# A change to a kernel

A Trainium2 kernel in raw Bass. Each change is traced through the code before it is run; then its result is given, and at the end why.

## The inputs

From the reference program:

~~~python
kernel_name = 'mk_gnn_resnorm_d4_gnn_r8_c5d5e4'
~~~

The reference program's inputs, by name, type and shape:

~~~text
x: float32 [6250, 128]
src: int32 [100000]
dst: int32 [100000]
edge_attr_32: float32 [100000, 32]
edge_type_8: int32 [100000]
L0_gnn_qW: float32 [128, 128]
L0_gnn_qb: float32 [128]
L0_gnn_kW: float32 [128, 128]
L0_gnn_kb: float32 [128]
L0_gnn_vW: float32 [128, 128]
L0_gnn_vb: float32 [128]
L0_gnn_eW: float32 [32, 8]
L0_gnn_eb: float32 [8]
L0_gnn_oW: float32 [128, 128]
L0_gnn_ob: float32 [128]
L0_gnn_ln1_g: float32 [128]
L0_gnn_ln1_b: float32 [128]
L0_gnn_f1W: float32 [128, 512]
L0_gnn_f1b: float32 [512]
L0_gnn_lnf_g: float32 [512]
L0_gnn_lnf_b: float32 [512]
L0_gnn_f2W: float32 [512, 128]
L0_gnn_f2b: float32 [128]
L0_gnn_ln2_g: float32 [128]
L0_gnn_ln2_b: float32 [128]
L2_gnn_W1: float32 [128, 128]
L2_gnn_a_src1: float32 [4, 32]
L2_gnn_a_dst1: float32 [4, 32]
L2_gnn_b1: float32 [128]
L2_gnn_W2: float32 [128, 128]
L2_gnn_a_src2: float32 [1, 128]
L2_gnn_a_dst2: float32 [1, 128]
L2_gnn_b2: float32 [128]
L3_gnn_weight: float32 [8, 128, 128]
L3_gnn_root: float32 [128, 128]
L3_gnn_bias: float32 [128]
~~~

## The kernel

This version passes the check below. Parts that the changes do not touch are left out, as marked.

~~~python
from contextlib import ExitStack, contextmanager
import concourse.bass as bass
from concourse import mybir
from concourse.alu_op_type import AluOpType as ALU
ACT = mybir.ActivationFunctionType
AX = mybir.AxisListType.X
F32 = mybir.dt.float32
BF16 = mybir.dt.bfloat16
I32 = mybir.dt.int32
ENG = mybir.EngineType
P = 128
N, E, D, FFN, EDIM, NREL = 6250, 100000, 128, 512, 32, 8
# ... lines 13 to 18 left out
U = 4
NCH = -(-((E + TILES * (P - 1)) // P) // (2 * U)) * (2 * U)
NG = NCH // U
RING = 4
# ... lines 23 to 43 left out
def after(eng, sem, value):
    if isinstance(value, int) and value <= 0:
        return
    eng.wait_ge(sem, value)
def apart(eng, sem, value):
    if isinstance(value, int) and value <= 0:
        return
    eng.wait_ge(sem, value)
    eng.nop(nofuse=True)
# ... lines 53 to 61 left out
def within(step, n=NG):
    return not isinstance(step, int) or step < n
# ... lines 64 to 76 left out
    return act.activation(to, to, ACT.Relu, bias=m.ones[:, 0:1], scale=-1.0)
# ... lines 78 to 170 left out
def build_records(nc, m, A, sem):
# ... lines 172 to 174 left out
    s_tr, s_trc, s_bias, s_rec = sem("attr_turned"), sem("attr_turned_copied"), sem("bias_made"), sem("record_made")
# ... lines 176 to 178 left out
    with ExitStack() as ctx:
        def sb(name, shape, dt=F32):
            return ctx.enter_context(nc.sbuf_tensor(name, shape, dt))
# ... lines 182 to 217 left out
                def turn(r, k, i):
                    pe.wait_ge(s_attr[k], i * 16 + 16)
                    for q in range(4):
                        last = pe.transpose(m.ps_t[:, k, q * P:q * P + EP], attr[:, k, q * P:(q + 1) * P],
                                            m.ident[0:EP, 0:EP])
                    last.then_inc(s_tr, 1)
                    pe.wait_ge(s_trc, r + 1)
                    after(pe, s_rec, r - 1)
                    for q in range(4):
                        last = pe.matmul(m.ps_k[0:EP, k, q * EDIM:(q + 1) * EDIM], attr_t[:, k, q, 0:EP],
                                         m.edge_w[:, :], start=True, stop=True)
                    last.then_inc(s_bias, 1)
# ... lines 230 to 232 left out
                def copy(r, k, i):
                    after(act, s_bias, r - 1)
                    act.wait_ge(s_tr, r + 1)
                    act.copy(attr_t[:, k, :, 0:EP], m.ps_t[:, k, :].rearrange("p (q e) -> p q e", q=4)[:, :, 0:EP]
                             ).then_inc(s_trc, 1)
# ... lines 238 to 282 left out
def plan_chunks(nc, m, A, sem, meanwhile):
# ... lines 284 to 291 left out
    half = NCH // 2
    with ExitStack() as ctx:
        def sb(name, shape, dt=F32):
            return ctx.enter_context(nc.sbuf_tensor(name, shape, dt))
        cnt, cnt_i, nch = sb("cnt", [TILES, 1]), sb("cnt_i", [TILES, 1], I32), sb("nch", [TILES, 1])
        slack, last = sb("slack", [TILES, 1]), sb("last_chunk", [TILES, 1])
# ... lines 298 to 593 left out
        pool.indirect_dma_start(m.adj_dram, bass.IndirectOffsetOnAxis(ap=m.t_idx[:, c:c + 1], axis=0),
                                m.t_val[:, c:c + 1], None).then_inc(m.s_scatter, 16)
def allocate(nc, ctx):
    def sb(name, shape, dt=F32):
        return ctx.enter_context(nc.sbuf_tensor(name, shape, dt))
    m = Core()
    m.ident, m.ones, m.upto = sb("ident", [P, P]), sb("ones", [P, P]), sb("upto", [P, TILES])
# ... lines 601 to 613 left out
    m.X = sb("X", [P, NT, D])
# ... lines 615 to 618 left out
    m.dst_slot, m.etype, m.chunk_cut = sb("dst_slot", [P, NCH]), sb("etype", [P, NCH]), sb("chunk_cut", [P, NCH])
    m.src_idx, m.rel_idx = sb("src_idx", [P, NCH], I32), sb("rel_idx", [P, NCH], I32)
    m.is_last = sb("is_last", [P, NCH])
# ... lines 622 to 624 left out
    m.node_ramp_i, m.node_ramp = sb("node_ramp_i", [P, P], I32), sb("node_ramp", [P, P])
# ... lines 626 to 628 left out
    m.ps_t = ctx.enter_context(nc.psum_tensor("ps_t", [P, 2, 512], F32))
    m.ps_k = ctx.enter_context(nc.psum_tensor("ps_k", [P, 2, 512], F32))
    m.ps_o = ctx.enter_context(nc.psum_tensor("ps_o", [P, 2, 2, 512], F32))
# ... lines 632 to 644 left out
    m.ident_h = sb("ident_h", [P, P], BF16)
# ... lines 646 to 651 left out
def edge_buffers(nc, ctx, m):
    def sb(name, shape, dt=F32):
        return ctx.enter_context(nc.sbuf_tensor(name, shape, dt))
# ... lines 655 to 657 left out
    m.R = sb("R", [P, NCH, RECW])
    m.scratch = m.acc[:, :, :].rearrange("p t w -> p (t w)")
def project(nc, sem, m, tag, prepare, weight, width, finish, table=None, table_width=0, ends=None):
    s_in, s_tr, s_trc = sem(tag + "_staged"), sem(tag + "_turned"), sem(tag + "_turned_copied")
# ... lines 662 to 665 left out
    with ExitStack() as ctx:
        staged = ctx.enter_context(nc.sbuf_tensor(tag + "_in", [P, 2, D], F32))
        rows_t = ctx.enter_context(nc.sbuf_tensor(tag + "_t", [P, 2, D], F32))
        out = ctx.enter_context(nc.sbuf_tensor(tag + "_o", [P, 2, width], F32))
        with nc.Block() as block:
# ... lines 671 to 698 left out
            def _(pe):
                def body(t, k, i):
# ... lines 701 to 707 left out
                    last.then_inc(s_mm, 1)
                in_pairs(pe, NT, body)
            @block.scalar
            def _(act):
                def body(t, k, i):
                    act.wait_ge(s_tr, t + 1)
                    after(act, s_mm, t - 1)
                    act.copy(rows_t[:, k, :], m.ps_t[:, k, 0:P]).then_inc(s_trc, 1)
# ... lines 716 to 733 left out
def project_rows(nc, sem, m, tag, prepare, weight, finish, scatter=0):
    B = 5
    s_in, s_tr, s_trc = sem(tag + "_staged"), sem(tag + "_turned"), sem(tag + "_turned_copied")
    s_mm, s_out = sem(tag + "_product"), sem(tag + "_out")
    turned = [m.ps_t, m.ps_k]
    with ExitStack() as ctx:
        staged = ctx.enter_context(nc.sbuf_tensor(tag + "_in", [P, 2, B, D], F32))
        rows_t = ctx.enter_context(nc.sbuf_tensor(tag + "_t", [P, 2, B, P], F32))
        with nc.Block() as block:
# ... lines 743 to 762 left out
            def _(pe):
                def body(i, k, _):
# ... lines 765 to 768 left out
                    last.then_inc(s_tr, 1)
                    pe.wait_ge(s_trc, i + 1)
# ... lines 771 to 774 left out
                    last.then_inc(s_mm, 1)
                in_rounds(NT // B, 2, body)
            @block.scalar
            def _(act):
                def body(i, k, _):
# ... lines 780 to 782 left out
                    act.copy(rows_t[:, k, 4, :], turned[k][:, 1, 0:P]).then_inc(s_trc, 1)
                in_rounds(NT // B, 2, body)
def layer_norm(nc, sem, m, tag, rows, gain=None, shift=None, add=None, scatter=(0, 0)):
    s_var, s_rstd = sem(tag + "_variance"), sem(tag + "_rstd")
    with ExitStack() as ctx:
        def sb(name, shape):
            return ctx.enter_context(nc.sbuf_tensor(tag + name, shape, F32))
# ... lines 790 to 828 left out
def score_pass(nc, sem, m, tag, table, width, heads):
# ... lines 830 to 832 left out
    s_tr, s_trc, s_ex = sem(tag + "_turned"), sem(tag + "_turned_copied"), sem(tag + "_spread")
    s_used = sem(tag + "_used")
    s_st, s_st_tr, s_run, s_back = (sem(tag + n) for n in ("_scores_staged", "_scores_turned", "_run", "_run_back"))
    s_flag, s_sent = sem(tag + "_flagged"), sem(tag + "_sent")
    G = RING * U
    rows, w = G * heads, heads + 1
    HOTS = 2 * RING
    last_round = NG // RING - 1
    with ExitStack() as ctx:
        def sb(name, shape, dt=F32):
            return ctx.enter_context(nc.sbuf_tensor(tag + name, shape, dt))
        got = sb("_got", [P, RING, U, width])
        hot = m.scratch[:, 0:HOTS * U * P].rearrange("p (s u n) -> p s u n", s=HOTS, u=U)
        hot_t = sb("_hot_t", [P, 2, U, P])
        dots = sb("_dots", [P, U, heads])
        value, last = sb("_value", [P, G, heads]), sb("_last", [P, G, heads])
        cut, run = sb("_cut", [rows, P]), sb("_run", [rows, P])
        sent, present, found = sb("_sent", [P, 2, G, w]), sb("_present", [P, G]), sb("_found", [P, G, heads])
        tops = m.scratch[:, HOTS * U * P:HOTS * U * P + U * NT * heads].rearrange("p (u t h) -> p u t h", u=U, t=NT)
        scores_t, scores_back = m.ps_o[0:rows, 0, 0, 0:2 * P], m.ps_o[:, 0, 1, 0:rows]
# ... lines 853 to 857 left out
        with nc.Block() as block:
# ... lines 859 to 869 left out
            def _(sp):
                def fill(t):
                    sp.dma_start(m.adj[bass.ds(t * P, P), 0:AROW].rearrange("p (a c) -> p a c", a=14),
                                 m.zeros[:, :].unsqueeze(1).broadcast_to([P, 14, AROW // 14])).then_inc(s_fill, 16)
# ... lines 874 to 890 left out
            def _(pe):
                def turn_scores(r):
# ... lines 893 to 895 left out
                    pe.transpose(scores_t[:, P:2 * P], last[:, :, :].rearrange("p g h -> p (g h)"), m.ident[:, :]
                                 ).then_inc(s_st_tr, 1)
                def turn_back(r):
                    apart(pe, s_run, r + 1)
                    apart(pe, s_flag, r)
                    pe.transpose(scores_back, run[:, :], m.ident[0:rows, 0:rows]).then_inc(s_back, 1)
                def send(r, k, q):
                    if q == 0:
                        apart(pe, s_flag, r + 1)
                    for u in range(U):
                        c = q * U + u
                        mm = pe.matmul(m.ps_o[:, 1, k, c * w:(c + 1) * w], hot[:, k * RING + q, u, :], sent[:, k, c, :],
                                       start=True, stop=True)
                    mm.then_inc(s_sent, 1)
                def turn(j, s8):
                    pe.wait_ge(s_oh, j + 1)
                    for u in range(U):
                        mm = pe.transpose(m.ps_t[:, s8 % 2, u * P:(u + 1) * P], hot[:, s8, u, :], m.ident[:, :])
                    mm.then_inc(s_tr, 1)
                def body(j, s8, i):
# ... lines 916 to 918 left out
                    pe.wait_ge(s_trc, j + 1)
                    for u in range(U):
                        mm = pe.matmul(m.ps_k[:, k, u * D:(u + 1) * D], hot_t[:, k, u, :],
                                       m.own[:, bass.ds(tiles[u], 1), :], start=True, stop=True)
                    mm.then_inc(s_ex, 1)
# ... lines 924 to 941 left out
            def _(act):
                def stage_scores(r):
                    act.wait_ge(s_used, r * RING + RING)
# ... lines 945 to 947 left out
                    act.copy(last[:, :, :], m.is_last[:, here].unsqueeze(2).broadcast_to([P, G, heads])
                             ).then_inc(s_st, 1)
# ... lines 950 to 957 left out
                def copy(j, k):
                    act.wait_ge(s_tr, j + 1)
                    after(act, s_ex, j - 1)
                    act.copy(hot_t[:, k, :, :], m.ps_t[:, k, :].rearrange("p (u e) -> p u e", u=U)).then_inc(s_trc, 1)
                def stage_one_hot(j, s8):
                    after(act, s_sent, j - 7)
                    one_hot_act(act, m, hot[:, s8, :, :], j).then_inc(s_oh, 1)
# ... lines 965 to 970 left out
            def _(dve):
                def score(j, s8, i, meanwhile):
# ... lines 973 to 983 left out
                    dve.drain().then_inc(s_used, 1)
                    return tiles
                def scan(r):
                    dve.wait_ge(s_st_tr, r + 1)
# ... lines 988 to 998 left out
                def find(r, k):
                    dve.wait_ge(s_sent, r * RING + RING)
# ... lines 1001 to 1013 left out
                def twin(j, s8, i):
                    dve.wait_ge(s_keys[s8 % 2], i * (16 * HOTS // 2) + 16 * (s8 // 2 + 1))
                    for u in range(3):
                        c, half = bass.ds(j * 3 + (EARLY + u), 1), s8 % 2 + u
# ... lines 1018 to 1051 left out
def value_pass(nc, sem, m, tag, heads, scatter):
    s_oh, s_rows = sem(tag + "_one_hot"), [sem(f"{tag}_rows{k}") for k in range(2)]
    s_tr, s_trc, s_ex = sem(tag + "_turned"), sem(tag + "_turned_copied"), sem(tag + "_spread")
    s_d, s_p, s_wr = sem(tag + "_differences"), sem(tag + "_weights"), sem(tag + "_weighted")
    s_sum, s_acc = sem(tag + "_summed"), sem(tag + "_added")
    W = D + heads + NREL
    span = heads
    with ExitStack() as ctx:
        def sb(name, shape):
            return ctx.enter_context(nc.sbuf_tensor(tag + name, shape, F32))
        hot = sb("_hot", [P, RING, U, P])
        hot_t = ctx.enter_context(nc.sbuf_tensor(tag + "_hot_t", [P, 2, U, P], BF16))
        parts = ctx.enter_context(nc.sbuf_tensor(tag + "_parts", [P, 3, NT, span], BF16))
# ... lines 1065 to 1067 left out
        weighted = sb("_weighted", [P, 2, U, W])
# ... lines 1069 to 1080 left out
        with nc.Block() as block:
# ... lines 1082 to 1091 left out
            def _(pe):
                def total(j, s):
                    k = s % 2
                    pe.wait_ge(s_wr, j + 1)
                    after(pe, s_acc, j - 1)
                    for u in range(U):
                        last = pe.matmul(m.ps_o[:, k, u // 2, (u % 2) * W:(u % 2 + 1) * W], hot[:, s, u, :],
                                         weighted[:, k, u, :], start=True, stop=True)
                    last.then_inc(s_sum, 1)
                def body(j, s, i):
                    k = s % 2
                    pe.wait_ge(s_oh, j + 1)
                    for u in range(U):
                        last = pe.transpose(m.ps_t[:, k, u * P:(u + 1) * P], hot[:, s, u, :], m.ident[:, :])
                    last.then_inc(s_tr, 1)
# ... lines 1107 to 1109 left out
                    pe.wait_ge(s_trc, j + 1)
                    after(pe, s_d, j - 1)
                    for u in range(U):
                        for part in range(3):
                            last = pe.matmul(m.ps_k[:, k, u * span:(u + 1) * span], hot_t[:, k, u, :],
                                             parts[:, part, bass.ds(tiles[u], 1), :], start=(part == 0), stop=(part == 2))
                    last.then_inc(s_ex, 1)
# ... lines 1117 to 1120 left out
            def _(act):
                def copy(j, k):
                    act.wait_ge(s_tr, j + 1)
                    after(act, s_ex, j - 1)
                    act.copy(hot_t[:, k, :, :], m.ps_t[:, k, :].rearrange("p (u e) -> p u e", u=U)).then_inc(s_trc, 1)
                def body(j, s, i):
# ... lines 1127 to 1131 left out
                    act.activation(weighted[:, k, :, D:D + heads], diff[:, k, :, :], ACT.Exp).then_inc(s_p, 1)
                    if within(j + 3):
                        stage(j + 3, (s + 3) % RING)
                def stage(j, s):
                    after(act, s_sum, j - 3)
                    one_hot_act(act, m, hot[:, s, :, :], j).then_inc(s_oh, 1)
# ... lines 1138 to 1142 left out
            def _(dve):
                def add(j, k):
                    tiles = tiles_of_chunks(nc, m, ENG.DVE, j)
                    dve.wait_ge(s_sum, j + 1)
# ... lines 1147 to 1160 left out
                def differences(j, s):
                    k = s % 2
                    dve.wait_ge(s_ex, j + 1)
                    spread = m.ps_k[:, k, 0:U * span].rearrange("p (u h) -> p u h", u=U)
                    dve.tensor_tensor(diff[:, k, :, :], m.R[:, cols(j), R_BIAS:R_BIAS + heads], spread[:, :, 0:heads],
                                      ALU.subtract)
                def body(j, s, i):
# ... lines 1168 to 1172 left out
                    dve.drain().then_inc(s_wr, 1)
                    if within(j + 1):
                        dve.sem_inc(s_d, 1)
                    if began(j - 2):
                        dve.sem_inc(s_acc, 1)
# ... lines 1178 to 1184 left out
def relation_pass(nc, sem, m, tag, table):
    HOTS = 4
    s_oh, s_tr, s_trc, s_ex, s_w = (sem(tag + n) for n in ("_one_hot", "_turned", "_turned_copied", "_spread", "_weights"))
    s_hw, s_sum, s_acc = (sem(tag + n) for n in ("_weighted", "_summed", "_added"))
    s_gather, base = m.s_gather, list(m.gathered)
    with ExitStack() as ctx:
        def sb(name, shape, dt=F32):
            return ctx.enter_context(nc.sbuf_tensor(tag + name, shape, dt))
        got, hot, hot_t = sb("_got", [P, RING, U, D]), sb("_hot", [P, HOTS, U, P]), sb("_hot_t", [P, 2, U, P])
        hot_w, kind = sb("_hot_w", [P, 2, U, P]), sb("_kind", [P, U, NREL])
        weights = sb("_weights", [P, 2, U])
        with nc.Block() as block:
# ... lines 1197 to 1206 left out
            def _(pe):
                def turn(j, s):
                    pe.wait_ge(s_oh, j + 1)
                    after(pe, s_trc, j - 1)
                    for u in range(U):
                        mm = pe.transpose(m.ps_t[:, s % 2, u * P:(u + 1) * P], hot[:, s % HOTS, u, :], m.ident[:, :])
                    mm.then_inc(s_tr, 1)
                def spread(j, s):
                    tiles = tiles_of_chunks(nc, m, ENG.PE, j)
                    pe.wait_ge(s_trc, j + 1)
                    after(pe, s_w, j - 1)
                    for u in range(U):
                        mm = pe.matmul(m.ps_k[:, s % 2, u * NREL:(u + 1) * NREL], hot_t[:, s % 2, u, :],
                                       m.top[:, bass.ds(tiles[u], 1), H0:2 * H0], start=True, stop=True)
                    mm.then_inc(s_ex, 1)
                def body(j, s, i):
# ... lines 1223 to 1230 left out
                    for u in range(U):
                        last = pe.matmul(m.ps_o[:, k, 0, u * D:(u + 1) * D], hot_w[:, k, u, :], got[:, s, u, :],
                                         start=True, stop=True)
                    last.then_inc(s_sum, 1)
# ... lines 1235 to 1239 left out
            def _(act):
                def copy(j, s):
                    act.wait_ge(s_tr, j + 1)
                    after(act, s_ex, j - 1)
                    act.copy(hot_t[:, s % 2, :, :], m.ps_t[:, s % 2, :].rearrange("p (u e) -> p u e", u=U)).then_inc(s_trc, 1)
                def body(j, s, i):
# ... lines 1246 to 1249 left out
                    for u in range(U):
                        last = act.mul(hot_w[:, s % 2, u, :], hot[:, s % HOTS, u, :], weights[:, s % 2, u:u + 1])
                    last.then_inc(s_hw, 1)
# ... lines 1253 to 1256 left out
            def _(dve):
                def stage_one_hot(j, s):
                    after(dve, s_hw, j - HOTS + 1)
                    one_hot(dve, m, hot[:, s % HOTS, :, :], cols(j), U).then_inc(s_oh, 1)
# ... lines 1261 to 1270 left out
                def body(j, s, i):
# ... lines 1272 to 1276 left out
                    dve.wait_ge(s_sum, j + 1)
# ... lines 1278 to 1281 left out
                    dve.sem_inc(s_acc, 1)
# ... lines 1283 to 1287 left out
def feed_forward(nc, sem, m, rows, out):
    B = 5
    s_in, s_tr, s_trc, s_h = sem("ff_staged"), sem("ff_turned"), sem("ff_turned_copied"), sem("ff_hidden")
# ... lines 1291 to 1294 left out
    with ExitStack() as ctx:
        def sb(name, shape):
            return ctx.enter_context(nc.sbuf_tensor("ff_" + name, shape, F32))
        x = sb("x", [P, 2, B, D])
        product, product_last = m.ps_k[:, 1, :].rearrange("p (b d) -> p b d", b=4), m.ps_t[:, 1, P:P + D]
# ... lines 1300 to 1303 left out
        with nc.Block() as block:
# ... lines 1305 to 1355 left out
            def _(pe):
                def second(i):
                    pe.wait_ge(s_gtc, i * C + C)
                    after(pe, s_out, i)
                    for b in range(B):
                        for c in range(C):
                            mm = pe.matmul(product[:, b, :] if b < 4 else product_last, hid_t[:, c, b, :],
                                           m.w_f2[:, c, :], start=(c == 0), stop=(c == C - 1))
                    mm.then_inc(s_y, 1)
                def body(i, k, _):
                    pe.wait_ge(s_in, i + 1)
                    for b in range(B):
                        mm = pe.transpose(m.ps_t[:, b // 4, (b % 4) * P:(b % 4 + 1) * P], x[:, k, b, :], m.ident[:, :])
                    mm.then_inc(s_tr, 1)
                    pe.wait_ge(s_trc, i * 2 + 2)
# ... lines 1371 to 1376 left out
                    for c in range(C):
                        for b in range(B):
                            to = banks[c][:, b * P:(b + 1) * P] if b < 4 else banks[4][:, c * P:(c + 1) * P]
                            mm = pe.transpose(to, hid[:, b, c * P:(c + 1) * P], m.ident[:, :])
                        mm.then_inc(s_gt, 1)
# ... lines 1382 to 1384 left out
            def _(act):
                with act.Fori(0, NT // B) as i:
                    act.wait_ge(s_tr, i + 1)
                    act.copy(x_t[:, 0:4, :], m.ps_t[:, 0, :].rearrange("p (b n) -> p b n", b=4)).then_inc(s_trc, 1)
                    act.copy(x_t[:, 4, :], m.ps_t[:, 1, 0:P]).then_inc(s_trc, 1)
                    for c in range(C):
                        act.wait_ge(s_gt, i * C + (c + 1))
                        act.activation(hid_t[:, c, 0:4, :], banks[c].rearrange("p (b n) -> p b n", b=4), ACT.Gelu,
                                       bias=m.b_lnf[:, c:c + 1], scale=m.g_lnf[:, c:c + 1])
                    for c in range(C):
                        act.activation(hid_t[:, c, 4, :], banks[4][:, c * P:(c + 1) * P], ACT.Gelu,
                                       bias=m.b_lnf[:, c:c + 1], scale=m.g_lnf[:, c:c + 1]).then_inc(s_gtc, 1)
# ... lines 1397 to 1450 left out
def appnp_layer(nc, sem, m):
    PARTS, RA, RP, BODY, LOT = 3, 3, 4, 12, 7
    s_mm, s_free, s_hot, s_hp = (sem("hop_" + n) for n in ("product", "bank_free", "extra_hot", "parts"))
# ... lines 1454 to 1456 left out
    with ExitStack() as ctx:
        def sb(name, shape, dt=F32):
            return ctx.enter_context(nc.sbuf_tensor("hop_" + name, shape, dt))
        parts = [sb(f"parts{k}", [P, VT, PARTS, D], BF16) for k in range(2)]
        adj = [sb(f"adj{k}", [P, AROW], BF16) for k in range(RA)]
        hot, ahead = sb("hot", [P, 2, XT, P], BF16), sb("extra_ahead", [P, XT])
        total = sb("total", [P, LOT, D])
# ... lines 1464 to 1475 left out
        with nc.Block() as block:
# ... lines 1477 to 1491 left out
            def _(pe):
                def blocks(at, i, hop, extra):
# ... lines 1494 to 1496 left out
                    for s in range(TILES):
                        last = pe.matmul(bank(at), adj[slot][:, s * P:(s + 1) * P], rows(hop, s),
                                         start=(s == 0), stop=(s == TILES - 1 and extra))
                    return last
                def tile(t, b, i, hop):
# ... lines 1502 to 1504 left out
                    for k in range(XT):
                        last = pe.matmul(bank(at), hot[:, (hop + b) % 2, k, :], rows(hop, TILES + k),
                                         start=False, stop=(k == XT - 1))
                    last.then_inc(s_mm, 1)
# ... lines 1509 to 1515 left out
            def _(dve):
                def split(hop, t, n, of, left):
                    to = [parts[hop % 2][:, bass.ds(t, n), k, :] for k in range(PARTS)]
# ... lines 1519 to 1570 left out
                for hop in range(HOPS):
# ... lines 1572 to 1574 left out
                    for k in range(XT):
                        summed(hop * VT + k, 0)
                        split(hop, TILES + k, 1, total[:, 0:1, :], total[:, 1:2, :])
                    tiles(dve, lambda t, b, i: tile(t, b, i, hop))
    layer_norm(nc, sem, m, "ln_l1", m.X[:, :, :])
def last_of_round(dve, m):
    G, rounds = RING * U, NCH // (RING * U)
    refs, ramp = m.chunk_ref[:, :].rearrange("p (r g) -> p r g", g=G), m.tmp[0:1, 0:G]
    to = refs.bitcast(F32)
    cuts = m.chunk_cut[0:1, :].rearrange("p (r g) -> p r g", g=G)
    dve.tensor_scalar(ramp, m.node_ramp[0:1, 0:G], -float(G - 1), None, ALU.add)
    dve.memset(to, 0.0)
    dve.drain()
    dve.scalar_tensor_tensor(to[:, :, 0:G - 1], cuts[:, :, 1:G], -1.0,
                             ramp[:, 0:G - 1].unsqueeze(1).broadcast_to([1, rounds, G - 1]), ALU.is_lt, ALU.mult)
    dve.drain()
    for g in range(G - 2, -1, -1):
        dve.tensor_tensor(to[:, :, g:g + 1], to[:, :, g:g + 1], to[:, :, g + 1:g + 2], ALU.min)
        dve.drain()
    whole = rounds // 3 * 3
    for k in range(3):
        for a, b, step in ((k, whole, 3), (whole + k, whole + k + 1, 1)):
            if a < min(b, rounds):
                dve.tensor_scalar(refs[:, a:b:step, :], to[:, a:b:step, :], float(G * k + G - 1), None, ALU.add)
def refs_of_chunks(nc, m, engine, chunks, low=0, high=3 * RING * U - 1):
    _, refs = nc.values_load_multi_w_load_instructions(
        m.chunk_ref[0:1, chunks], engines=[engine], min_val=low, max_val=high,
        skip_runtime_bounds_check_because="the table holds places in three rounds of chunks")
    return refs
def split_in_three(dve, parts, of, rest):
    dve.tensor_copy(parts[0], of)
    dve.drain()
    dve.tensor_tensor(rest, of, parts[0], ALU.subtract)
    dve.drain()
    dve.tensor_copy(parts[1], rest)
    dve.drain()
    dve.tensor_tensor(parts[2], rest, parts[1], ALU.subtract)
def in_steps(n, ring, tail, body):
    for j in range(n + tail):
        body(j, j % ring, j // ring)
# ... lines 1615 to 1621 stand in the diff
    s_oh, s_tr, s_trc, s_ex, s_used = (sem(tag + n) for n in ("_one_hot", "_turned", "_turned_copied", "_spread", "_scored"))
    s_st, s_st_tr, s_run, s_back = (sem(tag + n) for n in ("_scores_staged", "_scores_turned", "_run", "_run_back"))
    s_flag, s_sent, s_top, s_fade = (sem(tag + n) for n in ("_flagged", "_sent", "_tops", "_fade"))
    s_nx, s_gap, s_p, s_wr = (sem(tag + n) for n in ("_top_spread", "_gap", "_weights", "_weighted"))
    s_sum, s_acc = ([sem(f"{tag}{n}{h}") for h in range(2)] for n in ("_summed", "_added"))
    s_rows, s_own, s_own_exp = (sem(tag + n) for n in ("_loop_rows", "_loop_gap", "_loop_exp"))
    acc = m.sums[:, 0:NT * heads * W1].rearrange("p (t h c) -> p t h c", t=NT, h=heads)
    rows_acc = m.sums[:, 0:NT * heads * W1].rearrange("p (t c) -> p t c", t=NT)
    with ExitStack() as ctx:
# ... lines 1631 to 1637 stand in the diff
        cut, run = sb("_cut", [rows, P]), sb("_run", [rows, P])
        sent, present, found = sb("_sent", [P, 3, G, w], BF16), sb("_present", [P, G]), sb("_found", [P, heads, G])
        flagged, rest, reached = sb("_flagged", [P, G, heads]), sb("_rest", [P, G, heads]), sb("_reached", [P, U, heads])
        fall, fade = sb("_fall", [P, 3, heads]), sb("_fade", [P, 3, heads])
        gap, drop = sb("_gap", [P, 2, U, heads]), sb("_drop", [P, U, heads])
        weighted = sb("_weighted", [P, 2, U, heads, W1])
        scores_t, scores_back = m.ps_o[0:rows, 1, 0, 0:2 * P], m.ps_o[:, 1, 0, 0:rows]
        results, top_spread = m.ps_o[:, 1, 0, 2 * P:2 * P + G * w], m.ps_o[:, 1, 1, 0:U * 3 * heads]
        def spread(k):
            return m.ps_k[:, k, 0:U * 3 * heads]
        def turned(k):
            return m.ps_t[:, k, 0:U * P // 2].bitcast(BF16)
        def product(u):
            return m.ps_o[:, 0, u // 2, (u % 2) * heads * W1:(u % 2 + 1) * heads * W1]
        with nc.Block() as block:
            @block.gpsimd
            def _(pool):
                for j in range(NG):
                    apart(pool, s_used, j - RING + 1)
                    apart(pool, s_wr, j - STEPS + 1)
                    for u in range(U):
                        c = j * U + u
                        pool.indirect_dma_start(got[:, j % STEPS, u, :], None, table, bass.IndirectOffsetOnAxis(
# ... lines 1661 to 1773 stand in the diff
                held = {}
                def add(j, s, u):
                    tile = bass.ds(held["tiles"][u], 1)
                    if u == 0 and (s - LAG - 3) % RING == 0:
                        k = (s - LAG - 3) // RING % 3
                        for h in range(heads):
                            a = acc[:, tile, h, :]
                            dve.scalar_tensor_tensor(a, a, fade[:, k, h:h + 1], product(u)[:, h * W1:(h + 1) * W1].unsqueeze(1),
                                                     ALU.mult, ALU.add)
                        return
                    a = rows_acc[:, tile, :]
                    dve.tensor_tensor(a, a, product(u).unsqueeze(1), ALU.add)
                def body(j, s, i):
                    q, r, k = s % RING, i * 3 + (s // RING - 1), (s // RING - 1) % 3
                    scoring, adding = within(j), live(j - LAG - 3)
                    comparing, weighing, rounding = live(j - LAG), live(j - LAG - 1), live(r, NR)
                    if adding:
                        if s == 0 or "tiles" not in held:
                            held["tiles"] = tiles_of_chunks(nc, m, ENG.DVE, j - (LAG + 3))
                        dve.wait_ge(s_sum[0], j - LAG - 2)
                        if (s - LAG - 3) % RING == 0:
                            dve.wait_ge(s_fade, i * 3 + ((s - LAG - 3) // RING + 1))
                        add(j, s, 0)
                    if scoring:
                        dve.wait_ge(s_ex, j + 1)
                        dve.wait_ge(s_gather[q], i * (16 * U * 3) + (base[q] + 16 * U * (s // RING + 1)))
                        dve.tensor_reduce(dots[:, 0, :, :], spread(s % 2).rearrange("p (u k h) -> p u h k", u=U, k=3), AX, ALU.add)
                    if q == 0 and rounding:
                        dve.wait_ge(s_st_tr, r + 1)
                        dve.tensor_scalar(cut[:, 1:P], scores_t[:, P:2 * P - 1], -BIG, None, ALU.mult)
                    dve.drain()
                    if adding:
                        add(j, s, 1)
                    if scoring:
                        dve.tensor_tensor(dots[:, 1, :, :], dots[:, 0, :, :], got[:, s, :, D:D + heads], ALU.add)
                    if q == 0 and rounding:
                        dve.tensor_tensor_scan(run[:, :], cut[:, :], scores_t[:, 0:P], -BIG, ALU.add, ALU.max)
                    dve.drain()
                    if adding:
                        dve.sem_inc(s_acc[0], 1)
                    if q == 0 and rounding:
                        dve.sem_inc(s_run, 1)
                    if adding:
                        dve.wait_ge(s_sum[1], j - LAG - 2)
                        add(j, s, 2)
                    if scoring:
                        dve.scalar_tensor_tensor(score[:, s, :, :], dots[:, 1, :, :], 0.2, dots[:, 1, :, :], ALU.mult, ALU.max)
                    if comparing:
                        dve.wait_ge(s_nx, j - LAG + 1)
                        dve.tensor_reduce(reached[:, :, :], top_spread.rearrange("p (u k h) -> p u h k", u=U, k=3), AX, ALU.add)
                    dve.drain()
                    if scoring:
                        dve.sem_inc(s_used, 1)
                    if adding:
                        add(j, s, 3)
                    if comparing:
                        dve.tensor_tensor(gap[:, (s - LAG) % 2, :, :], reached[:, :, :], score[:, (s - LAG) % STEPS, :, :],
                                          ALU.subtract)
                    if weighing:
                        dve.wait_ge(s_p, j - LAG)
                        at = weighted[:, (s - LAG - 1) % 2, :, :, :]
                        dve.tensor_tensor(at[:, :, :, 0:C],
                                          got[:, (s - LAG - 1) % STEPS, :, 0:D].rearrange("p u (h c) -> p u h c", h=heads),
                                          at[:, :, :, C:W1].broadcast_to([P, U, heads, C]), ALU.mult)
                    if s < STEPS - 1 and live(j + 1 - LAG - 3):
                        held["tiles"] = tiles_of_chunks(nc, m, ENG.DVE, j - (LAG + 2))
                    if q == 2 and rounding:
                        held["ref"] = refs_of_chunks(nc, m, ENG.DVE, bass.ds(r * G, 1), k * G, k * G + G - 1)
                    if q == 0 and rounding:
                        dve.wait_ge(s_back, r + 1)
                        flags = m.is_last[:, bass.ds(r * G, G)]
                        dve.tensor_tensor(flagged[:, :, :], scores_back.rearrange("p (g h) -> p g h", g=G),
                                          flags.unsqueeze(2).broadcast_to([P, G, heads]), ALU.mult)
                        dve.tensor_copy(sent[:, k, :, 3 * heads], flags)
                    res = results.rearrange("p (g w) -> p g w", g=G)
                    if q == 2 and rounding:
                        dve.wait_ge(s_sent, r * RING + RING)
                        dve.tensor_scalar(present[:, :], res[:, :, 3 * heads], BIG, -BIG, ALU.mult, ALU.add)
                        dve.tensor_reduce(found[:, :, :], res[:, :, 0:3 * heads].rearrange("p g (k h) -> p h g k", k=3), AX, ALU.add)
                    dve.drain()
                    if comparing:
                        dve.sem_inc(s_gap, 1)
                    if weighing:
                        dve.sem_inc(s_wr, 1)
                    if adding:
                        dve.sem_inc(s_acc[1], 1)
                    if q == 0 and rounding:
                        split_in_three(dve, [sent[:, k, :, n * heads:(n + 1) * heads] for n in range(3)], flagged[:, :, :],
                                       rest[:, :, :])
                        dve.drain().then_inc(s_flag, 1)
                    if q == 2 and rounding:
                        here = bass.ds(r * G, G)
                        dve.tensor_tensor(found[:, :, :], found[:, :, :],
                                          present[:, :].unsqueeze(1).broadcast_to([P, heads, G]), ALU.add)
# ... lines 1868 to 1879 left out
                        dve.drain().then_inc(s_top, 1)
# ... lines 1881 to 2079 left out
~~~

## The check

Each version is built for the chip and then run in the instruction-level simulator with its race detector on. The run must end, and the outputs must be finite and agree with the reference within bounds. A version can fail by a data race, a semaphore race, a deadlock, NaN or inf, wrong values, a read of memory that it has not written, or a refusal by the build. The simulator fills memory that was never written with NaN and refuses most reads of bytes that still belong to an earlier tile.

## Change 1, to the kernel above

~~~diff
--- before.py
+++ after.py
@@ -1615,7 +1615,7 @@
 def live(step, n=NG):
     return began(step) and within(step, n)
 def gat_pass(nc, sem, m, tag, table, heads):
-    STEPS, LAG = 12, 7
+    STEPS, LAG, AHEAD, HOTS, TURNS = 12, 7, 3, 13, 10
     C, G = D // heads, RING * U
     W1, rows, w, NR = D // heads + 1, RING * U * heads, 3 * heads + 1, NG // RING
     s_gather, base = m.s_gather, list(m.gathered)
@@ -1631,7 +1631,8 @@
         def sb(name, shape, dt=F32):
             return ctx.enter_context(nc.sbuf_tensor(tag + name, shape, dt))
         got = sb("_got", [P, STEPS, U, D + 4])
-        hot, hot_h, hot_t = sb("_hot", [P, STEPS, U, P]), sb("_hot_h", [P, STEPS, U, P], BF16), sb("_hot_t", [P, STEPS, U, P], BF16)
+        hot = sb("_hot", [P, HOTS, U, P])
+        hot_h, hot_t = sb("_hot_h", [P, TURNS, U, P], BF16), sb("_hot_t", [P, TURNS, U, P], BF16)
         tops, top_parts = sb("_tops", [P, heads, 1 + NCH]), sb("_top_parts", [P, 3 * heads, 3 * G], BF16)
         score, dots = sb("_score", [P, STEPS, U, heads]), sb("_dots", [P, 2, U, heads])
         value, last = sb("_value", [P, G, heads]), sb("_last", [P, G, heads])
@@ -1661,113 +1662,120 @@
                             ap=m.src_idx[:, c:c + 1], axis=0)).then_inc(s_gather[j % RING], 16)
             @block.tensor
             def _(pe):
-                def turn(j, s):
+                def turn(j):
                     pe.wait_ge(s_oh, j + 1)
                     for u in range(U):
-                        mm = pe.transpose(turned(s % 2)[:, u * P:(u + 1) * P], hot_h[:, s % STEPS, u, :], m.ident_h[:, :])
+                        mm = pe.transpose(turned(j % 2)[:, u * P:(u + 1) * P], hot_h[:, j % TURNS, u, :], m.ident_h[:, :])
                     mm.then_inc(s_tr, 1)
                 def send(r, k, q):
                     pe.wait_ge(s_flag, r + 1)
                     for u in range(U):
                         c = q * U + u
-                        mm = pe.matmul(results[:, c * w:(c + 1) * w], hot_h[:, k * RING + q, u, :], sent[:, k, c, :],
+                        mm = pe.matmul(results[:, c * w:(c + 1) * w], hot_h[:, (r * RING + q) % TURNS, u, :], sent[:, k, c, :],
                                        start=True, stop=True)
                     mm.then_inc(s_sent, 1)
-                def spread_scores(j, s):
+                def spread_scores(j):
                     tiles = tiles_of_chunks(nc, m, ENG.PE, j)
                     pe.wait_ge(s_trc, j + 1)
                     after(pe, s_used, j - 1)
                     for u in range(U):
-                        mm = pe.matmul(spread(s % 2)[:, u * 3 * heads:(u + 1) * 3 * heads], hot_t[:, s % STEPS, u, :],
+                        mm = pe.matmul(spread(j % 2)[:, u * 3 * heads:(u + 1) * 3 * heads], hot_t[:, j % TURNS, u, :],
                                        m.a_d_parts[:, bass.ds(tiles[u], 1), 0:3 * heads], start=True, stop=True)
                     mm.then_inc(s_ex, 1)
-                def spread_tops(j, s, i):
-                    refs = refs_of_chunks(nc, m, ENG.PE, bass.ds((j - (LAG - 1)) * U, U))
-                    pe.wait_ge(s_top, i * 3 + ((s - LAG + 1) // RING + 1))
-                    after(pe, s_gap, j - LAG + 1)
+                def spread_tops(j):
+                    refs = refs_of_chunks(nc, m, ENG.PE, bass.ds(j * U, U))
+                    pe.wait_ge(s_top, j // RING + 1)
+                    after(pe, s_gap, j)
                     for u in range(U):
-                        mm = pe.matmul(top_spread[:, u * 3 * heads:(u + 1) * 3 * heads], hot_t[:, (s - LAG + 1) % STEPS, u, :],
+                        mm = pe.matmul(top_spread[:, u * 3 * heads:(u + 1) * 3 * heads], hot_t[:, j % TURNS, u, :],
                                        top_parts[:, :, bass.ds(refs[u], 1)], start=True, stop=True)
                     mm.then_inc(s_nx, 1)
-                def total(j, s, half):
-                    after(pe, s_acc[half], j - LAG - 2)
+                def total(j, half):
+                    after(pe, s_acc[half], j)
                     for u in (2 * half, 2 * half + 1):
-                        mm = pe.matmul(product(u), hot[:, (s - LAG - 2) % STEPS, u, :],
-                                       weighted[:, (s - LAG) % 2, u, :, :].rearrange("p h c -> p (h c)"), start=True, stop=True)
+                        mm = pe.matmul(product(u), hot[:, j % HOTS, u, :],
+                                       weighted[:, j % 2, u, :, :].rearrange("p h c -> p (h c)"), start=True, stop=True)
                     mm.then_inc(s_sum[half], 1)
+                def turn_round(r):
+                    after(pe, s_top, r)
+                    apart(pe, s_st, r + 1)
+                    pe.transpose(scores_t[:, 0:P], value[:, :, :].rearrange("p g h -> p (g h)"), m.ident[:, :])
+                    pe.transpose(scores_t[:, P:2 * P], last[:, :, :].rearrange("p g h -> p (g h)"), m.ident[:, :]
+                                 ).then_inc(s_st_tr, 1)
                 def body(j, s, i):
-                    q, r, k = s % RING, i * 3 + (s // RING - 1), (s // RING - 1) % 3
-                    rounding, totalling = live(r, NR), live(j - LAG - 2)
-                    if q == 0 and rounding:
-                        after(pe, s_top, r)
-                        apart(pe, s_st, r + 1)
-                        pe.transpose(scores_t[:, 0:P], value[:, :, :].rearrange("p g h -> p (g h)"), m.ident[:, :])
-                        pe.transpose(scores_t[:, P:2 * P], last[:, :, :].rearrange("p g h -> p (g h)"), m.ident[:, :]
-                                     ).then_inc(s_st_tr, 1)
+                    q, r = s % RING, j // RING - 1
+                    rounding, done = live(r, NR), j - LAG - 2
                     if q in (1, 2) and rounding:
-                        send(r, k, 2 * q - 2)
-                        send(r, k, 2 * q - 1)
+                        send(r, r % 3, 2 * q - 2)
+                        send(r, r % 3, 2 * q - 1)
                     if within(j + 1):
-                        spread_scores(j + 1, s + 1)
-                    if totalling:
-                        pe.wait_ge(s_wr, j - LAG - 1)
-                        total(j, s, 0)
+                        spread_scores(j + 1)
+                    if q == 3 and live(j - LAG):
+                        spread_tops(j - LAG)
+                    if live(done):
+                        pe.wait_ge(s_wr, done + 1)
+                        total(done, 0)
                     if q == 0 and rounding:
                         apart(pe, s_run, r + 1)
                         pe.transpose(scores_back, run[:, :], m.ident[0:rows, 0:rows]).then_inc(s_back, 1)
-                    if within(j + 2):
-                        turn(j + 2, s + 2)
-                    if q == 2 and totalling:
-                        total(j, s, 1)
-                    if live(j - LAG + 1):
-                        spread_tops(j, s, i)
-                    if q != 2 and totalling:
-                        total(j, s, 1)
-                turn(0, 0)
-                turn(1, 1)
-                spread_scores(0, 0)
+                    if q == 3 and within(j):
+                        turn_round(j // RING)
+                    if within(j + AHEAD):
+                        turn(j + AHEAD)
+                    if live(done):
+                        total(done, 1)
+                    if q != 2 and live(j - LAG + 1):
+                        spread_tops(j - LAG + 1)
+                for j in range(AHEAD):
+                    turn(j)
+                spread_scores(0)
                 in_steps(NG, STEPS, LAG + 2, body)
             @block.scalar
             def _(act):
-                def copy(j, s):
+                def copy(j):
                     act.wait_ge(s_tr, j + 1)
-                    after(act, s_nx, j - STEPS + 1)
-                    act.copy(hot_t[:, s % STEPS, :, :], turned(s % 2).rearrange("p (u e) -> p u e", u=U)).then_inc(s_trc, 1)
-                def stage_one_hot(j, s):
-                    after(act, s_sum[1], j - STEPS + 1)
-                    to = hot[:, s % STEPS, :, :]
+                    after(act, s_nx, j - TURNS + 1)
+                    act.copy(hot_t[:, j % TURNS, :, :], turned(j % 2).rearrange("p (u e) -> p u e", u=U)).then_inc(s_trc, 1)
+                def distances(j):
+                    after(act, s_sum[1], j - HOTS + 1)
                     for u in range(U):
-                        act.activation(to[:, u, :], m.node_ramp[:, :], ACT.Abs, bias=m.dst_slot[:, bass.ds(j * U + u, 1)], scale=-1.0)
+                        act.activation(hot[:, j % HOTS, u, :], m.node_ramp[:, :], ACT.Abs,
+                                       bias=m.dst_slot[:, bass.ds(j * U + u, 1)], scale=-1.0)
+                def one_hots(j):
+                    to = hot[:, j % HOTS, :, :]
                     act.drain()
-                    act.activation(hot_h[:, s % STEPS, :, :], to, ACT.Relu, bias=m.ones[:, 0:1], scale=-1.0)
+                    after(act, s_sent, j - TURNS + 1)
+                    act.activation(hot_h[:, j % TURNS, :, :], to, ACT.Relu, bias=m.ones[:, 0:1], scale=-1.0)
                     act.activation(to, to, ACT.Relu, bias=m.ones[:, 0:1], scale=-1.0).then_inc(s_oh, 1)
                 def body(j, s, i):
-                    r = i * 3 + s // RING
-                    if within(j + 2):
-                        stage_one_hot(j + 2, s + 2)
+                    r = j // RING
+                    if within(j + AHEAD):
+                        distances(j + AHEAD)
+                    if s % RING == 3 and within(j):
+                        after(act, s_st_tr, r)
+                        act.copy(last[:, :, :], m.is_last[:, bass.ds(r * G, G)].unsqueeze(2).broadcast_to([P, G, heads]))
+                        act.wait_ge(s_used, j + 1)
+                        act.copy(value[:, :, :], score[:, s - 3:s + 1, :, :].rearrange("p s u h -> p (s u) h")).then_inc(s_st, 1)
+                    if within(j + AHEAD):
+                        one_hots(j + AHEAD)
                     if s % RING == 3 and live(r - 1, NR):
-                        k = (s // RING - 1) % 3
+                        k = (r - 1) % 3
                         act.wait_ge(s_top, r)
                         after(act, s_acc[1], (r - 4) * RING + RING)
                         act.activation(fade[:, k, :], fall[:, k, :], ACT.Exp).then_inc(s_fade, 1)
-                    if within(j + 2):
-                        copy(j + 2, s + 2)
-                    if s % RING == 3 and within(j):
-                        act.wait_ge(s_used, j + 1)
-                        after(act, s_st_tr, r)
-                        act.copy(value[:, :, :], score[:, s - 3:s + 1, :, :].rearrange("p s u h -> p (s u) h"))
-                        act.copy(last[:, :, :], m.is_last[:, bass.ds(r * G, G)].unsqueeze(2).broadcast_to([P, G, heads])
-                                 ).then_inc(s_st, 1)
+                    if within(j + AHEAD - 1):
+                        copy(j + AHEAD - 1)
                     if live(j - LAG):
                         act.wait_ge(s_gap, j - LAG + 1)
                         after(act, s_sum[1], j - LAG - 1)
                         act.activation(drop[:, :, :], gap[:, (s - LAG) % 2, :, :], ACT.Relu)
                         act.drain()
                         act.activation(weighted[:, (s - LAG) % 2, :, :, C], drop[:, :, :], ACT.Exp, scale=-1.0).then_inc(s_p, 1)
-                stage_one_hot(0, 0)
-                stage_one_hot(1, 1)
-                copy(0, 0)
-                copy(1, 1)
+                for j in range(AHEAD):
+                    distances(j)
+                    one_hots(j)
+                    if j < AHEAD - 1:
+                        copy(j)
                 in_steps(NG, STEPS, LAG, body)
             @block.vector
             def _(dve):
~~~

### Trace

1. The hunks, in order.
 - Constants: AHEAD=3, HOTS=13, TURNS=10 are added; STEPS=12 and LAG=7 stay.
 - Buffers: `hot` goes to 13 slots, `hot_h` and `hot_t` to 10.
 - PE helpers: `turn`, `send`, `spread_scores`, `spread_tops` and `total` now index by absolute step.
 - PE body: `turn_round` moves from step 4r+4 to the middle of step 4r+3. At q==2 the `spread_tops` is deferred to early q==3. `total(.,1)` now precedes `spread_tops`. Turning runs three ahead.
 - ACT: one-hot making is split into `distances` and `one_hots`. Staging of `last`/`value` moves before `one_hots`, and `copy` runs two ahead.

2. Space. A fp32 slot is U*P*4 = 2048 bytes and a BF16 slot is 1024. The growth is +2048 - 2*1024 - 2*1024 = -2048 bytes, so less is used.

3. Does `hot` with 13 slots lose live data? `distances(j)` waits `s_sum[1]` >= j-12, so total(j-13,1) is done, which is the last reader of slot j%13. For j=13 that is s_sum[1]>=1, posted by PE body 9, and ACT issues it in body 10. `total(done)` reads `hot[:, done % HOTS]`. The index and the guard agree.

4. `hot_h` with 10 slots. `one_hots(j)` writes after `s_sent` >= j-9, so the send of step j-10 is done. PE issues turn(j-10) before that send, and MATMULs complete in order by the Trainium skill's TensorE page, so both readers are finished. For j=10: s_sent>=1, send(0,0,0) in PE body 5, ACT body 7. For step 13: s_sent>=4, PE body 6, ACT body 10. `send` reads `(r*RING+q)%TURNS` with q being its own argument: r=2, q=3 gives step 11, slot 1, as written by one_hots(11).

5. `hot_t` with 10 slots. `copy(j)` waits `s_nx` >= j-9, so spread_tops(j-10) is done. ACT body b copies step b+2 and needs spread_tops(b-8), issued in PE body b-2, or b-1 where deferred. `spread_scores` of that step came earlier.

6. PSUM `turned(j%2)` holds two banks while three turns run ahead. Can turn(2) overwrite bank 0 while copy(0) reads it? In the prologue turn(2) waits `s_oh`>=3. ACT issues copy(0), distances(1), one_hots(1), copy(1), distances(2), `act.drain()`, and only then the Relu that brings s_oh to 3. The drain puts copy(0) behind. In body b, turn(b+3) uses the bank of step b+1, and spread_scores(b+1) just before waited s_trc>=b+2. Closed for turn(3): s_trc>=2.

7. Deferred `spread_tops`. Bodies 7, 7, 8, 9, 11, 11 issue steps 0, 1, 2, 3, 4, 5: body 6 and body 10 skip, body 7 and body 11 do two. NCH is ceil(106223/128) = 830 rounded to 832 if TILES is 49, so NG=208. Step 207 goes at j=213, with 213%4=1, so it is not skipped. Each waits s_top>=j//4+1 and s_gap>=j, which keeps `top_spread` away from the DVE read of the prior step. In body 7 the second waits s_gap>=1, from DVE body 7's compare of step 0, which needs s_nx>=1, given by the first.

8. Is there a cycle in body 7? That second `spread_tops` is last in PE body 7, after total, turn_round(1) and turn(10). turn_round(1) needs s_st>=2; ACT body 7 stages after s_used>=8; DVE body 7 posts s_used after waiting s_nx>=1; the early spread_tops(0) has given that. It needs s_top>=1, from DVE body 6, whose find needs s_sent>=4 from PE body 6's start. The early placement breaks what would have been a cycle.

9. Middle trip, j=23 (q=3, r=5).
 - PE: spread_scores(24) needs s_trc>=25 (ACT body 22) and s_used>=23 (DVE body 22). spread_tops(16) needs s_gap>=16 (DVE body 22) and s_top>=5 (DVE body 22).
 - total(14,0) needs s_wr>=15 (DVE body 22) and s_acc[0]>=14, posted by DVE body 23 before its s_nx wait.
 - turn_round(5) needs ACT staging, which needs s_used>=24 from DVE body 23; that needs s_nx>=17 (just issued), s_sum[1]>=14 (PE body 22) and s_ex>=24 (PE body 22).
 - turn(26) needs ACT one_hots(26), after staging. total(14,1) needs s_acc[1]>=14 at the end of DVE body 23, which needs s_p>=16 from ACT body 22.
 - ACT weight(16) in body 23 needs s_gap>=17 from DVE body 23 and s_sum[1]>=15 from PE body 23, and nothing there waits for it.
 No cycle.

10. q==0, j=24: DVE waits s_st_tr>=6 (rounds 0..5), given by turn_round(5) in PE body 23. Its s_back comes after s_run in PE body 24 before turn(27). q==2, j=26: both sends come first, and DVE's s_sent>=24 is met. PE total(17,1) then waits DVE's end, which needs s_nx>=20, meaning steps to 19, and step 19 was issued in body 25. Good.

11. Bank ps_o[:,1,0] holds `scores_t`, `scores_back` and `results`. Does the earlier turn_round(r) collide with DVE? It waits s_top>=r, posted by a drained instruction after the results read in DVE body 4r+2. The next DVE access to the bank is `cut` behind s_st_tr>=r+1, the transpose back is behind s_run, and sends are behind s_flag. Every hand-over has a wait.

12. Staging. `last` is written after s_st_tr>=r, `value` after that and s_used, and the increment sits on `value`. ACT is strict FIFO by the PSUM page of the Trainium skill, so the increment on the later copy follows `last`. Both are full writes before turn_round reads. The `score` slots s-3..s are rewritten by DVE nine steps later.

13. Other slots. `weighted[:, done%2]`: done=j-9 has the parity of j-7, as ACT writes it. ACT's r=j//RING equals i*3+s//4, and (r-1)%3 is the old k. The fade wait at DVE step j needs ACT body j-3. For the tail, turn_round runs to j=207, r=51; sends to body 210; fade of round 51 in ACT body 211; weight 207 in body 214; total 207 in PE body 216. Counts complete.

14. No operand is new in kind, and every semaphore keeps one producer with growing counts. The riskiest access is the turn(2) write of bank 0 in the prologue, closed by `act.drain()` before the third s_oh; next is the staging chain in q==3, closed by the early spread_tops. The omitted lines are unchanged. The forecast is that the version passes.

Verdict before the run: it passes the check (chance of passing: 88 in 100).

### Result

The version passed the check. It also gave the right result on a Trainium2 chip.

## Why change 1 passed

A near version failed with a data race:

~~~text
PsumBankConflict: PSUM bank conflict (core 0): PE WRITE(ps_o) and the earlier DVE READ(ps_o) both use PSUM bank 7, partitions 0-31, and nothing orders them: the earlier instruction is DVE instruction #8381 and engine PE is only synchronized with DVE instructions through #8379.
Prior Instruction I-108937 : DVE TensorReduce wait:S[g1p_top_spread]>=2 out=[dt.float32@g1p_reached_set:[[16, 128], [1, 16]]] in=[dt.float32@ps_o_set+1664:[[2048, 128], [12, 4], [1, 4], [4, 3]]] op=AluOpType.add axis=AxisListType.X 
[cut]
~~~

From that version to this one (the hunks that bear on the fault; 5 others are left out):

~~~diff
--- before.py
+++ after.py
@@ -1643,7 +1644,5 @@
         weighted = sb("_weighted", [P, 2, U, heads, W1])
         scores_t, scores_back = m.ps_o[0:rows, 1, 0, 0:2 * P], m.ps_o[:, 1, 0, 0:rows]
-        results = m.ps_o[:, 1, 0, 2 * P:2 * P + G * w]
-        def top_spread(k):
-            return m.ps_o[:, 1, 1, k * P:k * P + U * 3 * heads]
+        results, top_spread = m.ps_o[:, 1, 0, 2 * P:2 * P + G * w], m.ps_o[:, 1, 1, 0:U * 3 * heads]
         def spread(k):
             return m.ps_k[:, k, 0:U * 3 * heads]
@@ -1673,81 +1672,84 @@
                     for u in range(U):
                         c = q * U + u
-                        mm = pe.matmul(results[:, c * w:(c + 1) * w], hot_h[:, k * RING + q, u, :], sent[:, k, c, :],
+                        mm = pe.matmul(results[:, c * w:(c + 1) * w], hot_h[:, (r * RING + q) % TURNS, u, :], sent[:, k, c, :],
                                        start=True, stop=True)
                     mm.then_inc(s_sent, 1)
-                def spread_scores(j, s):
+                def spread_scores(j):
                     tiles = tiles_of_chunks(nc, m, ENG.PE, j)
                     pe.wait_ge(s_trc, j + 1)
                     after(pe, s_used, j - 1)
                     for u in range(U):
-                        mm = pe.matmul(spread(s % 2)[:, u * 3 * heads:(u + 1) * 3 * heads], hot_t[:, s % STEPS, u, :],
+                        mm = pe.matmul(spread(j % 2)[:, u * 3 * heads:(u + 1) * 3 * heads], hot_t[:, j % TURNS, u, :],
                                        m.a_d_parts[:, bass.ds(tiles[u], 1), 0:3 * heads], start=True, stop=True)
                     mm.then_inc(s_ex, 1)
-                def spread_tops(j, s, i):
-                    refs = refs_of_chunks(nc, m, ENG.PE, bass.ds((j - (LAG - 1)) * U, U))
-                    pe.wait_ge(s_top, i * 3 + ((s - LAG + 1) // RING + 1))
-                    after(pe, s_gap, j - LAG)
+                def spread_tops(j):
+                    refs = refs_of_chunks(nc, m, ENG.PE, bass.ds(j * U, U))
+                    pe.wait_ge(s_top, j // RING + 1)
+                    after(pe, s_gap, j)
                     for u in range(U):
-                        mm = pe.matmul(top_spread((s - LAG + 1) % 2)[:, u * 3 * heads:(u + 1) * 3 * heads], hot_t[:, (s - LAG + 1) % STEPS, u, :],
+                        mm = pe.matmul(top_spread[:, u * 3 * heads:(u + 1) * 3 * heads], hot_t[:, j % TURNS, u, :],
                                        top_parts[:, :, bass.ds(refs[u], 1)], start=True, stop=True)
                     mm.then_inc(s_nx, 1)
-                def total(j, s, half):
-                    after(pe, s_acc[half], j - LAG - 2)
+                def total(j, half):
+                    after(pe, s_acc[half], j)
                     for u in (2 * half, 2 * half + 1):
-                        mm = pe.matmul(product(u), hot[:, (s - LAG - 2) % STEPS, u, :],
-                                       weighted[:, (s - LAG) % 2, u, :, :].rearrange("p h c -> p (h c)"), start=True, stop=True)
+                        mm = pe.matmul(product(u), hot[:, j % HOTS, u, :],
+                                       weighted[:, j % 2, u, :, :].rearrange("p h c -> p (h c)"), start=True, stop=True)
                     mm.then_inc(s_sum[half], 1)
+                def turn_round(r):
+                    after(pe, s_top, r)
+                    apart(pe, s_st, r + 1)
+                    pe.transpose(scores_t[:, 0:P], value[:, :, :].rearrange("p g h -> p (g h)"), m.ident[:, :])
+                    pe.transpose(scores_t[:, P:2 * P], last[:, :, :].rearrange("p g h -> p (g h)"), m.ident[:, :]
+                                 ).then_inc(s_st_tr, 1)
                 def body(j, s, i):
-                    q, r, k = s % RING, i * 3 + (s // RING - 1), (s // RING - 1) % 3
-                    rounding, totalling = live(r, NR), live(j - LAG - 2)
+                    q, r = s % RING, j // RING - 1
+                    rounding, done = live(r, NR), j - LAG - 2
                     if q in (1, 2) and rounding:
-                        send(r, k, 2 * q - 2)
-                        send(r, k, 2 * q - 1)
+                        send(r, r % 3, 2 * q - 2)
+                        send(r, r % 3, 2 * q - 1)
                     if within(j + 1):
-                        spread_scores(j + 1, s + 1)
-                    if totalling:
-                        pe.wait_ge(s_wr, j - LAG - 1)
-                        total(j, s, 0)
+                        spread_scores(j + 1)
+                    if q == 3 and live(j - LAG):
+                        spread_tops(j - LAG)
+                    if live(done):
+                        pe.wait_ge(s_wr, done + 1)
+                        total(done, 0)
                     if q == 0 and rounding:
                         apart(pe, s_run, r + 1)
                         pe.transpose(scores_back, run[:, :], m.ident[0:rows, 0:rows]).then_inc(s_back, 1)
-                    if q == RING - 1 and within(j):
-                        after(pe, s_top, r + 1)
-                        apart(pe, s_st, r + 2)
-                        pe.transpose(scores_t[:, 0:P], value[:, :, :].rearrange("p g h -> p (g h)"), m.ident[:, :])
-                        pe.transpose(scores_t[:, P:2 * P], last[:, :, :].rearrange("p g h -> p (g h)"), m.ident[:, :]
-                                     ).then_inc(s_st_tr, 1)
-                    if within(j + 2):
-                        turn(j + 2, s + 2)
-                    if q == 2 and totalling:
-                        total(j, s, 1)
-                    if live(j - LAG + 1):
-                        spread_tops(j, s, i)
-                    if q != 2 and totalling:
-                        total(j, s, 1)
-                turn(0, 0)
-                turn(1, 1)
-                spread_scores(0, 0)
+                    if q == 3 and within(j):
+                        turn_round(j // RING)
+                    if within(j + AHEAD):
+                        turn(j + AHEAD)
+                    if live(done):
+                        total(done, 1)
+                    if q != 2 and live(j - LAG + 1):
+                        spread_tops(j - LAG + 1)
+                for j in range(AHEAD):
+                    turn(j)
+                spread_scores(0)
                 in_steps(NG, STEPS, LAG + 2, body)
             @block.scalar
             def _(act):
-                def copy(j, s):
+                def copy(j):
                     act.wait_ge(s_tr, j + 1)
-                    after(act, s_nx, j - STEPS + 1)
-                    act.copy(hot_t[:, s % STEPS, :, :], turned(s % 2).rearrange("p (u e) -> p u e", u=U)).then_inc(s_trc, 1)
-                def distances(j, s):
-                    after(act, s_sum[1], j - STEPS + 1)
+                    after(act, s_nx, j - TURNS + 1)
+                    act.copy(hot_t[:, j % TURNS, :, :], turned(j % 2).rearrange("p (u e) -> p u e", u=U)).then_inc(s_trc, 1)
+                def distances(j):
+                    after(act, s_sum[1], j - HOTS + 1)
                     for u in range(U):
-                        act.activation(hot[:, s % STEPS, u, :], m.node_ramp[:, :], ACT.Abs,
+                        act.activation(hot[:, j % HOTS, u, :], m.node_ramp[:, :], ACT.Abs,
                                        bias=m.dst_slot[:, bass.ds(j * U + u, 1)], scale=-1.0)
-                def stage_one_hot(j, s):
-                    to = hot[:, s % STEPS, :, :]
+                def one_hots(j):
+                    to = hot[:, j % HOTS, :, :]
                     act.drain()
-                    act.activation(hot_h[:, s % STEPS, :, :], to, ACT.Relu, bias=m.ones[:, 0:1], scale=-1.0)
+                    after(act, s_sent, j - TURNS + 1)
+                    act.activation(hot_h[:, j % TURNS, :, :], to, ACT.Relu, bias=m.ones[:, 0:1], scale=-1.0)
                     act.activation(to, to, ACT.Relu, bias=m.ones[:, 0:1], scale=-1.0).then_inc(s_oh, 1)
                 def body(j, s, i):
-                    r = i * 3 + s // RING
-                    if within(j + 2):
-                        distances(j + 2, s + 2)
+                    r = j // RING
+                    if within(j + AHEAD):
+                        distances(j + AHEAD)
                     if s % RING == 3 and within(j):
                         after(act, s_st_tr, r)
@@ -1827,5 +1829,5 @@
                     if comparing:
                         dve.wait_ge(s_nx, j - LAG + 1)
-                        dve.tensor_reduce(reached[:, :, :], top_spread((s - LAG) % 2).rearrange("p (u k h) -> p u h k", u=U, k=3), AX, ALU.add)
+                        dve.tensor_reduce(reached[:, :, :], top_spread.rearrange("p (u k h) -> p u h k", u=U, k=3), AX, ALU.add)
                     dve.drain()
                     if scoring:
~~~

The easiest place to break is `top_spread`, one region in one PSUM bank that PE writes and DVE reads. `spread_tops(j)` runs `after(pe, s_gap, j)` before its matmuls. DVE raises `s_gap` for step j-1 only after the drain that follows its `tensor_reduce` of `top_spread`, so the bank is quiet. The deferral at `q != 2` moves steps 0, 4, 8 and so on to the next body, but the wait goes with them. The early call at q==3 comes before `turn_round`, so DVE gets its `s_nx` and no cycle forms.

The near version split `top_spread(k)` into two column ranges of the same bank and waited only `after(pe, s_gap, j - LAG)` while writing step j-LAG+1. That left the read of step j-LAG open. Its message shows a DVE read waiting `>=2` at `ps_o_set+1664`: 1536 plus 128, half 1, step 1. The PE write is likely the spread of step 2. Disjoint columns do not help: the message rules by bank and partitions, and the PSUM page of the Trainium skill, by bank and 32-partition quadrant, agrees. This version passed in the simulator and gave the right result on the chip.

The trace in hindsight. The forecast was right. Step 7 decided it with "Each waits s_gap>=j", supported by the order found in step 8.
- Step 7 is false in "ceil(106223/128) = 830": the code floors the inner division, giving 829. Rounding up to a multiple of 8 still gives 832 and NG=208.
- Step 8 is false in "last in PE body 7, after total": `done` is 7-9 = -2, so no total is due there. The order that matters stands.
- Step 9 is false in "r=5" for the PE body: `r` is 23//4-1 = 4, and only the `turn_round` argument is 5.

TILES and `began` rested on left-out lines. The result settles the doubts about 13 and 10 slots and about a cycle.

To carry over. When PE writes a PSUM region that DVE reads and the call is moved or the region split, check that the wait covers the latest read anywhere in that bank, and that the reader's own signal does not depend on a later PE instruction.
